# A change to a kernel

A Trainium2 kernel in raw Bass. Each change is traced through the code before it is run; then its result is given, and at the end why.

## The kernel

This version passes the check below. Parts that the changes do not touch are left out, as marked.

~~~python
from contextlib import ExitStack
import concourse.bass as bass
from concourse import mybir
ALU = mybir.AluOpType
ACT = mybir.ActivationFunctionType
AX = mybir.AxisListType
F32 = mybir.dt.float32
BF16 = mybir.dt.bfloat16
I32 = mybir.dt.int32
U32 = mybir.dt.uint32
ds = bass.ds
SP, PE = mybir.EngineType.SP, mybir.EngineType.PE
P = 128
MASKED = -1e30
EPS = 1e-5
SATURATED = 16.6355
UNROLL = 4
def bass_adaln_attention_moe(nc, x, wq, wk, wv, wo, gate_w, w_gate, w_up, w_down, ws_gate, ws_up,
                             ws_down, cond, w_mod, out):
    B, T, D = x.shape
    NE, _, M = w_gate.shape
    H, SINKS, WINDOW = 16, 4, 128
    DH = D // H
    SCALE = DH ** -0.5
    TOPK, ROUTE_SCALE = 2, 2.5
    C = D // P
    CH = H // C
    HG = H // 4
    TPB = T // P
    TILES = B * TPB
    GROUP = 4
    GPB = TPB // GROUP
    CAP = B * T // P + 1
    MAX_TILES = (B * T * TOPK - NE) // P + NE
    MAX_TILES += -MAX_TILES % UNROLL
    MIN_TILES = B * T * TOPK // P
    SURE = MIN_TILES + UNROLL
    SPARE = SURE + 2 * UNROLL - MIN_TILES
    TABLE = MAX_TILES + UNROLL
    ROWS = (NE * CAP + SPARE) * P
    NB = B * SINKS
    DA = DH + 1
    DX = D + 2
    NPAD = NE + SPARE
    HALVES = B * GPB
    SEG = HALVES * NE
    PER_HALF = GROUP * P * TOPK // P
    PART = GROUP // 2
    PARTS = HALVES + 1
    EARLY = 3 * UNROLL
    FULL_BY = 3
    EARLY_AT = HALVES - GPB
    TABLE_AT = 4
    assert ((FULL_BY + 1) * GROUP * P * TOPK - NE * (P - 1)) / P > EARLY - 1
    ROUND = 2.0 ** 23
    NR = NE + 2 * M
    assert WINDOW == P and D == 2 * P and M == P and H * SINKS == 64
    with ExitStack() as ctx:
        def sb(name, shape, dt=F32):
            return ctx.enter_context(nc.sbuf_tensor(name, shape, dt))
        def sem(name):
            return ctx.enter_context(nc.semaphore(name))
        slots = nc.dram_tensor("slots", (ROWS, DX), F32, kind="Internal").ap()
        ys = nc.dram_tensor("ys", (TOPK * B * T + NPAD * P, D), F32, kind="Internal").ap()
        mod_rows_out = nc.dram_tensor("mod_rows_out", (B, 4 * D), F32, kind="Internal").ap()
        bank = [ctx.enter_context(nc.psum_tensor(f"bank{i}", [P, 512], F32)) for i in range(8)]
# ... lines 67 to 104 left out
        GA, SB_, CB, GB = range(4)
        def normed(b, n):
            last = TPB - 2 if b == 0 else TPB - 1
            return (slice(0, 2), slice(2, last), slice(TPB - 1, TPB), slice(last, TPB - 1))[n]
        def norm_of(b, j):
            return 0 if j < 2 else 2 if j == TPB - 1 else 3 if b == 0 and j == TPB - 2 else 1
# ... lines 111 to 113 left out
        def scale_no(b, j):
            return b * (TPB - 1) + j
        def norm_no(b, n):
            return norms.index(f"{n}{b}") + 1
        PT_BANK = 6, 6, 4, 6, 5
        mod_bc = sb("mod_bc", [P, B * 4 * D])
        xs = sb("xs", [P, TILES * D])
        sm_stats = sb("sm_stats", [2 * NB, 6])
        sm_mv = sb("sm_mv", [2 * NB, 2])
# ... lines 123 to 140 left out
        HV = 8
# ... lines 142 to 168 left out
        sm_hrep = centred[:].rearrange("p a d -> p (a d)")
        sg = sb("sg", [P, UNROLL, M])
        act_sb = sb("act_sb", [P, UNROLL, M])
        act_t = sb("act_t", [P, UNROLL, P])
        logit = sb("logit", [P, TPB, NE])
        top_v = sb("top_v", [P, TPB, 8])
        top_i = sb("top_i", [P, TPB, 8], U32)
# ... lines 176 to 183 left out
        slot_i = sb("slot_i", [P, TOPK, TPB], I32)
        val_all = sb("val_all", [P, TOPK, TILES])
        e_neg = sb("e_neg", [P, TOPK * TILES])
        score = sb("score", [P, TOPK, TILES])
        total = sb("total", [P, TILES])
        w_tok = sb("w_tok", [P, TOPK * TILES])
        tile_no = sb("tile_no", [P, 1])
        ones_row = sb("ones_row", [P, SEG])
# ... lines 192 to 211 left out
        misc = sb("misc", [1, NE + 1], I32)
        xt = p_flat[:, 0:UNROLL * DX].rearrange("p (k d) -> p k d", d=DX)
        first_xt = [p_flat[:, n * DX:(n + 1) * DX] for n in range(H * P // DX)]
        first_xt += [wmod_flat[:, 12 * P + n * DX:12 * P + (n + 1) * DX] for n in range(EARLY - len(first_xt))]
        def xt_tile(t):
            return first_xt[t] if t < EARLY else xt[:, t % UNROLL, :]
        def xt_loads(t):
            return max(t // UNROLL + 1, EARLY // UNROLL) * 16
        pt_flat = pt_win[:].rearrange("p h n -> p (h n)")
        y_sb = [pt_flat[:, k * D:(k + 1) * D] for k in range(UNROLL)]
        y_more = sb("y_more", [P, UNROLL, D])
        y_sb += [y_more[:, k, :] for k in range(UNROLL)]
        row_i = sb("row_i", [P, SURE + UNROLL], I32)
        PAIR = 2
        PAIRS = TILES // PAIR
        AHEAD = 2 * (HALVES - 2) - 1
        got_mem = [h_flat[:, n * 1024:(n + 1) * 1024] for n in range(2)]
        got_mem += [wmod_flat[:, n * 1024:(n + 1) * 1024] for n in range(3)] + [pt_flat[:, 1024:2048]]
        RING = len(got_mem)
        got_mem = [got_mem[p % RING] for p in range(AHEAD)]
        got_mem += [w_gu[:, n * 1024:(n + 1) * 1024] for n in range(PAIRS - AHEAD)]
        got_pair = [m.rearrange("p (t n d) -> p t n d", t=PAIR, n=TOPK) for m in got_mem]
        LAG = 2 * UNROLL
        def half_loaded(h):
            started = lambda h: (h + 1) * PER_HALF + NE
            return started(h) if h >= FULL_BY else min(started(h) + EARLY, started(FULL_BY))
        def weigh_at(t):
            d, odd = divmod(t - half_loaded(0) - LAG - 2, 2)
            return d if d >= 0 and not odd and d < TILES else None
        KEEP = half_loaded(0) + 2 * LAG + UNROLL
        def first_bank(d):
            return bank[4] if d < HEAD else bank[d % 2]
        HEAD = sum(weigh_at(t) is not None for t in range(SURE))
        names = """
        ld_cond ld_wmod ld_small ld_wqk ld_wv ld_ws ld_exp pad_dmas
        const setup_ps cond_ready mod_rows mod_ready ld_wmod_rows ld_last
        col_ready mod_out mod_first mod_in sm_gate_sb
        sm_veps sm_rs sm_xnr sm_chain sm_hr sm_kqr sm_vr sm_ps sm_sub sm_exp sm_ptr
        sm_or sm_otr sm_done
        at_ch at_xn at_xnt at_h at_q at_k at_v at_qs at_ks at_vs at_log at_sub
        at_exp at_pt at_pts at_o at_on at_ot at_ots at_out at_x
        ln_ch ln_veps ln_rstd x_centred x_scaled h_cent h_ready wsd_ready
        tr_ps tr_sb gu_ps tanh_ready act_ch act_ready aps_ready act_t_sb y_ps y_added lg_ready top_ch rt_ch masks rank_ps
        rank_read slots_ready
        early_ready cnt_ps seg_ready seg_ps tb tables waited_apart e_ready part_ready both_ready gated_ready out_ready saved
        """.split()
        S = {n: sem(n) for n in names}
        COND_T, MOD_COLS, SMALL_T, MOD_GA_SB, MOD_CB_GB, SMALL_QK, SMALL_V, SMALL_GATE = range(1, 9)
        ld_x = [sem(f"ld_x{b}") for b in range(B)]
        (xt_in, ex_tr_ps, ex_ht, ex_gu_ps, ex_silu, ex_act_sb, ex_w, ex_y_ps, ex_y_sb, row_ready,
         y_out) = [
            [sem(f"{n}{k}") for k in range(UNROLL)] for n in """
            xt_in ex_tr_ps ex_ht ex_gu_ps ex_silu ex_act_sb ex_w ex_y_ps ex_y_sb row_ready
            y_out""".split()]
        four_out = [sem(f"four_out{n}") for n in range(2)]
        OWN = SURE - UNROLL - 1
        def y_out_sem(t):
            return y_out[t % UNROLL] if t >= OWN else four_out[t // UNROLL % 2]
        OWN_FOURS = SURE // UNROLL - 1
# ... lines 271 to 273 left out
        def got_sem(p):
            if p < AHEAD:
                return got_in[p % RING], 16 * PAIR * (p // RING + 1)
            if p == AHEAD:
                return got_late, 16 * PAIR
            return ld_x[p - AHEAD - 1], 32 + 16 * PAIR
        def got(d, n):
            return got_pair[d // PAIR][:, d % PAIR, n, :]
        def xcols(t):
            return xs[:, ds(t * D, D)]
        def part_no(half, lo=0):
            return half + (half == HALVES - 1 and lo > 0)
        def mbc(b, kind, n=1):
            return mod_bc[:, ds(b * (4 * D) + kind * D, n * D)]
        class Chain:
            def __init__(self, eng, s, i=0, per=0, at=0):
                self.eng, self.s, self.i, self.per, self.n = eng, s, i, per, at
            def done(self, ins, alone=False):
                ins.then_inc(self.s, 1)
                self.n += 1
                wait = wait_apart if alone else type(self.eng).wait_ge
                wait(self.eng, self.s, self.i * self.per + self.n)
        def wait_apart(eng, s, value):
            eng.wait_ge(s, value)
            if not isinstance(value, int):
                eng.sem_inc(S["waited_apart"], 1)
        def row_col(t):
            return t if t < SURE else SURE + t % UNROLL
        def pad_rows(j):
            return pads[:, 2 * j:2 * j + DX]
        def pad_experts(eng, engine, first):
            rows = nc.values_load_multi_w_load_instructions(
                misc[0:1, first:first + NE // 2], (engine,), min_val=0, max_val=ROWS - P,
                skip_runtime_bounds_check_because="a count of at most all tokens, on its expert's first row")[1]
            for j, row in enumerate(rows):
                eng.dma_start(slots[ds(row, P), :], pad_rows(first + j)).then_inc(S["pad_dmas"], 16)
        def tile_count(eng):
            eng.wait_ge(S["tables"], 3)
            owned = eng.value_load(misc[0:1, NE:NE + 1], min_val=1, max_val=MAX_TILES // UNROLL - 1 - OWN_FOURS)
            return owned, eng.snap(owned + 1)
        def table(engine, first, n, top):
            return nc.values_load_multi_w_load_instructions(
                tab[0:1, ds(first, n)], (engine,), min_val=0, max_val=top,
                skip_runtime_bounds_check_because="the experts' numbers and tiles are clamped where the table is made")[1]
        block = ctx.enter_context(nc.Block())
        @block.sync
        def _(sp):
# ... lines 321 to 330 left out
            def load_x(b):
                tiles = TPB - 1 if b == 0 else TPB
                sp.dma_start(xs[:, b * TPB * D:(b * TPB + tiles) * D].rearrange("p (j d) -> p j d", d=D),
                             x[b, 0:tiles * P, :].rearrange("(j p) d -> p j d", p=P)).then_inc(ld_x[b], 16)
# ... lines 335 to 366 left out
            def load(row, k, t=SURE):
                sp.dma_start(xt_tile(t) if t < EARLY else xt[:, k, :], slots[ds(row, P), :]).then_inc(xt_in[k], 16)
# ... lines 369 to 380 left out
            def load_rows(d):
                p, i = divmod(d, PAIR)
                if RING <= p < AHEAD:
                    sp.wait_ge(S["out_ready"], (p - RING + 1) * PAIR)
                sp.dma_start(got_pair[p][:, i], ys[d * TOPK * P:(d + 1) * TOPK * P, :]
                             .rearrange("(p n) d -> p n d", n=TOPK)).then_inc(got_sem(p)[0], 16)
            def save(t, n):
                sp.wait_ge(S["out_ready"], t + n)
                b, j = divmod(t, TPB)
                sp.dma_start(out[b, j * P:(j + n) * P, :].rearrange("(t p) d -> p t d", p=P),
                             xs[:, t * D:(t + n) * D].rearrange("p (t d) -> p t d", d=D)).then_inc(S["saved"], 16)
            def half_done(h):
                fours = half_loaded(h) // UNROLL
                tiles = range(fours * UNROLL)
                assert len(tiles) <= OWN + 1
                for n in range(2):
                    sp.wait_ge(four_out[n], 16 * sum(y_out_sem(t) is four_out[n] for t in tiles))
                if len(tiles) > OWN:
                    sp.wait_ge(y_out[OWN % UNROLL], 16)
# ... lines 400 to 433 left out
            for k in range(UNROLL):
                wait_apart(sp, y_out[k], (fours if k < UNROLL - 1 else fours + 1) * 16)
                wait_apart(sp, xt_in[k], sp.snap(fours + OWN_FOURS) * 16)
            for d in range(AHEAD * PAIR, TILES):
                load_rows(d)
            for t in range(kept, TILES - GROUP, PAIR):
                save(t, PAIR)
            for t in range(TILES - GROUP, TILES):
                save(t, 1)
            sp.wait_ge(S["saved"], 16 * (kept + (TILES - GROUP - kept) // PAIR + GROUP))
        @block.gpsimd
        def _(pool):
# ... lines 446 to 472 left out
            def last_norm(b):
                pool.wait_ge(S["ln_veps"], norm_no(b, "a"))
                pool.tensor_tensor(at_rs[:, 1:2], at_rs[:, 0:1], minus_half[:, 0:1], ALU.pow)\
                    .then_inc(S["ln_rstd"], 1)
# ... lines 477 to 490 left out
            c.done(pool.memset(pads[:, D:], -1.0))
            c.done(pool.iota(token2[:], pattern=[[2 * P, TILES]], base=0, channel_multiplier=2,
                             allow_small_or_imprecise_dtypes=True))
            c.done(pool.iota(pads[:, D::2], pattern=[[P, NPAD]], base=TOPK * B * T - 1, channel_multiplier=1,
# ... lines 495 to 505 left out
            def rsqrt(b, n):
                r = normed(b, n)
                pool.wait_ge(S["ln_veps"], norm_no(b, n))
                pool.tensor_tensor(rstd[:, r], veps[:, r], minus_half[:, r], ALU.pow).then_inc(S["ln_rstd"], 1)
            def scatter(j):
                for k in range(TOPK):
                    pool.indirect_dma_start(
                        out=slots, out_offset=bass.IndirectOffsetOnAxis(ap=slot_i[:, k, j:j + 1], axis=0),
                        in_=h_sb[:, j, :], in_offset=None).then_inc(scattered[j // 2], 16)
            def scale(b, j):
                pool.wait_ge(S["x_centred"], scale_no(b, j) + 1)
                pool.tensor_tensor(scaled[:, j, :], scaled[:, j, :], mbc(b, CB), ALU.mult).then_inc(S["x_scaled"], 1)
            rsqrt(0, 0)
            pool.wait_ge(S["ld_ws"], 48)
            pool.wait_ge(S["mod_first"], 16)
            scale(0, 0)
            scale(0, 1)
            for b in range(B):
                rsqrt(b, 1)
                scale(b, 2)
                scale(b, 3)
                if b > 0:
                    pool.wait_ge(S["slots_ready"], b * GPB)
                    scatter(GROUP)
                scale(b, 4)
                if b > 0:
                    scatter(GROUP + 1)
                    pool.wait_ge(S["y_ps"], b * TPB)
                pool.tensor_tensor(wsd_gated[:], wsd_sb[:], mbc(b, GB), ALU.mult).then_inc(S["wsd_ready"], 1)
                if b > 0:
                    scatter(GROUP + 2)
                scale(b, 5)
                if b > 0:
                    scatter(GROUP + 3)
                if b + 1 < B:
                    last_norm(b + 1)
                if b == 0:
                    rsqrt(b, 3)
                scale(b, 6)
                pool.wait_ge(S["slots_ready"], b * GPB + 1)
                scatter(0)
                scatter(1)
                if b + 1 < B:
                    rsqrt(b + 1, 0)
                rsqrt(b, 2)
                if b + 1 < B:
                    if b == 0:
                        pool.wait_ge(S["mod_in"], 16 * (B - 1))
                    scale(b + 1, 0)
                    scale(b + 1, 1)
                scatter(2)
                scatter(3)
            for part in range(HALVES - 1, PARTS):
                pool.wait_ge(S["slots_ready"], part + 1)
                for i in range(PART):
                    scatter(GROUP + (part - HALVES + 1) * PART + i)
            def put(col, y, done):
                pool.indirect_dma_start(out=ys, out_offset=bass.IndirectOffsetOnAxis(ap=row_i[:, col:col + 1], axis=0),
                                        in_=y_sb[y], in_offset=None).then_inc(done, 16)
            def add_out(d):
                pool.wait_ge(S["gated_ready"], d + 1)
                pool.tensor_tensor(xcols(d), xcols(d), got(d, 0), ALU.add).then_inc(S["out_ready"], 1)
            for t in range(SURE):
                pool.wait_ge(ex_y_sb[t % UNROLL], t // UNROLL + 1)
                put(row_col(t), t % (2 * UNROLL), y_out_sem(t))
# ... lines 571 to 575 left out
            with pool.Fori(1, fours) as owned:
                u = pool.snap(owned + OWN_FOURS)
                n = pool.snap(u + 1)
                for k in range(UNROLL):
                    wait_apart(pool, row_ready[k], n)
                    wait_apart(pool, ex_y_sb[k], n)
                    put(row_col(SURE + k), k, y_out[k])
            for d in range(sum(weigh_at(t - 2) is not None for t in range(SURE)), TILES):
                add_out(d)
        @block.scalar
        def _(act):
            copy = lambda o, i: act.activation(o, i, ACT.Copy)
            for cols, s in ((slice(0, 2 * D), "ld_wmod"), (slice(2 * D, 6 * D), "ld_wmod_rows")):
                act.dma_start(wmod_sb[:, :, cols], w_mod[:, cols].rearrange("(c p) n -> p c n", p=P)).then_inc(S[s], 16)
# ... lines 590 to 592 left out
            act.wait_ge(S["setup_ps"], COND_T)
            copy(cond_t[:].rearrange("p c b -> p (c b)"), bank[0][:, 0:C * B]).then_inc(S["cond_ready"], 1)
            act.wait_ge(S["const"], 3)
            act.activation(silu_first[:], minus_half[0:1, 0:1], ACT.Exp)
            for n, done in ((1, MOD_GA_SB), (2, MOD_CB_GB)):
                act.wait_ge(S["setup_ps"], done)
                copy(mod[:, n * 2 * D:(n + 1) * 2 * D], bank[4 + n][0:B, :]).then_inc(S["mod_rows"], 1)
            def small_probs():
                act.wait_ge(S["sm_ps"], 2)
                copy(sm_pt[:].rearrange("p b n -> p (b n)"), bank[2][0:H * SINKS, 0:B * NB]).then_inc(S["sm_ptr"], 1)
            def small_out_t():
                act.wait_ge(S["sm_ps"], 4)
                copy(sm_ot[:].rearrange("p c n -> p (c n)"), bank[3][:, 0:C * NB]).then_inc(S["sm_otr"], 1)
            def tanh(b, j):
                act.wait_ge(S["gu_ps"], b * TPB + j)
                act.activation(sg[:, (j - 1) % UNROLL, :], bank[1][:, NE:NE + M], ACT.Tanh, scale=0.5)\
                    .then_inc(S["tanh_ready"], 1)
            def act_copy(b, j):
                act.wait_ge(S["aps_ready"], b * TPB + j - 1)
                copy(act_t[:, (j - 2) % UNROLL, :], bank[2][:, 0:P]).then_inc(S["act_t_sb"], 1)
            def h_copy(b, j):
                act.wait_ge(S["tr_ps"], b * TPB + j + 1)
                copy(ht[:, j % UNROLL, :, :].rearrange("p c n -> p (c n)"), bank[0][:, 0:D]).then_inc(S["tr_sb"], 1)
            def at_exp(b, g):
                act.wait_ge(S["at_sub"], b * (HG + 1) + g + 1)
                if g == HG:
                    act.activation(p_sink[:], p_sink[:], ACT.Exp).then_inc(S["at_exp"], 1)
                    return
                for i in range(4):
                    h = 4 * g + i
                    last = act.activation(p_win[:, h, :], bank[4 + g % 2][:, i * P:(i + 1) * P], ACT.Exp, scale=SCALE,
                                          bias=less_max[:, h:h + 1])
                last.then_inc(S["at_exp"], 1)
            def at_probs(b, g):
                act.wait_ge(S["at_pt"], b * (HG + 1) + g + 1)
                if g < HG:
                    copy(pt_win[:, 4 * g:4 * g + 4, :].rearrange("p h n -> p (h n)"), bank[PT_BANK[g]][:])\
                        .then_inc(S["at_pts"], 1)
                else:
                    copy(pt_sink[:], bank[PT_BANK[g]][0:H * SINKS, 0:P]).then_inc(S["at_pts"], 1)
            def centre(b, j):
                act.wait_ge(S["ln_veps"], norm_no(b, norm_of(b, j)))
                if b > 0:
                    act.wait_ge(S["h_ready"], (b - 1) * TPB + j + 1)
                act.activation(scaled[:, j, :], xcols(b * TPB + j), ACT.Identity, bias=less_mean[:, j:j + 1])\
                    .then_inc(S["x_centred"], 1)
            def second_keys(b, heads):
                for i in heads:
                    last = act.activation(kt_bd[:, 1, i, :], bank[4][:, 2 * P:3 * P], ACT.Copy,
                                          scale=own_rows[:, i:i + 1])
                if i == CH - 1:
                    last.then_inc(S["at_qs"], 1)
            def queries(b):
                act.wait_ge(S["at_q"], b + 1)
                copy(qt[:].rearrange("p c n -> p (c n)"), bank[4][:, 0:D]).then_inc(S["at_qs"], 1)
            def own_values(b):
                act.wait_ge(S["at_v"], b + 1)
                copy(v_aug[:, :, 0:DH], bank[6][:, 0:D].rearrange("p (h s) -> p h s", s=DH))\
                    .then_inc(S["at_vs"], 1)
            act.wait_ge(S["const"], N_CONST)
# ... lines 653 to 658 left out
            act.wait_ge(S["setup_ps"], SMALL_GATE)
            copy(sm_ga[:], bank[1][0:NB, 0:D]).then_inc(S["sm_gate_sb"], 1)
            act.wait_ge(S["sm_sub"], 1)
            act.activation(sm_p[:], sm_p[:], ACT.Exp, scale=SCALE).then_inc(S["sm_exp"], 1)
            for b in range(B):
                if b > 0:
# ... lines 665 to 708 left out
                act.wait_ge(S["at_ot"], b + 1)
                copy(o_t[:].rearrange("p c n -> p (c n)"), bank[6][:, 0:D]).then_inc(S["at_ots"], 1)
                if b + 1 < B:
                    centre(b + 1, 0)
# ... lines 713 to 724 left out
            def ex_h(k, n):
                act.wait_ge(ex_tr_ps[k], n)
                copy(ht[:, k, :, :].rearrange("p c n -> p (c n)"), bank[k % 2][:, 0:D]).then_inc(ex_ht[k], 1)
            def ex_y(k, n, y):
                act.wait_ge(ex_y_ps[k], n)
                copy(y_sb[y], bank[6 + k % 2][:, 0:D]).then_inc(ex_y_sb[k], 1)
            def four_stored(t):
                if t % UNROLL == 0 and t >= 2 * UNROLL:
                    act.wait_ge(four_out[t // UNROLL % 2], t // (2 * UNROLL) * UNROLL * 16)
            def ex_s(k, n):
                act.wait_ge(ex_gu_ps[k], n)
                act.activation(sg[:, k, :], bank[2 + k % 2][:, 0:P], ACT.Silu).then_inc(ex_silu[k], 1)
            def weigh(d):
                act.wait_ge(*got_sem(d // PAIR))
                if d > 0:
                    act.wait_ge(S["both_ready"], d if d < HEAD else d - 1)
                act.activation(first_bank(d)[:, 0:D], got(d, 0), ACT.Copy, scale=w_tok[:, d:d + 1])\
                    .then_inc(S["part_ready"], 1)
            ex_h(0, 1)
            act.wait_ge(S["tables"], 1)
            act.activation(e_neg[:], val_all[:].rearrange("p k t -> p (k t)"), ACT.Exp, scale=-1.0)\
                .then_inc(S["e_ready"], 1)
            act.activation(silu_first[:], ones_row[0:1, 0:1], ACT.Silu)
# ... lines 748 to 777 left out
        def _(pe):
            mm = nc.tensor.matmul
            def transpose(o, i):
                n = i.shape[0]
                return nc.tensor.transpose(o, i, ident[0:n, 0:n])
            def at_tr(b):
                pe.wait_ge(S["at_xn"], b + 1)
                for k in range(C):
                    last = transpose(bank[7][:, k * P:(k + 1) * P], at_xn_sb[:, k * P:(k + 1) * P])
                last.then_inc(S["at_xnt"], 1)
            def at_qkv(b):
                pe.wait_ge(S["at_h"], b * C + C)
                for w, c, o, s in ((wk_sb, 0, bank[5][:, 0:P], "at_k"), (wq_sb, 0, bank[4][:, 0:P], None),
                                   (wq_sb, 1, bank[4][:, P:2 * P], None), (wk_sb, 1, bank[4][:, 2 * P:3 * P], "at_q")):
                    for k in range(C):
                        last = mm(o, w[:, k, c * P:(c + 1) * P], at_ht[:, k, :], start=(k == 0), stop=(k == C - 1))
                    if s:
                        last.then_inc(S[s], 1)
                for k in range(C):
                    last = mm(bank[6][:, 0:D], at_ht[:, k, :], wv_sb[:, k, :], start=(k == 0), stop=(k == C - 1))
                last.then_inc(S["at_v"], 1)
# ... lines 799 to 858 left out
            def small_probs_t():
                pe.wait_ge(S["sm_exp"], 1)
                for b in range(B):
                    last = transpose(bank[2][0:H * SINKS, b * NB:(b + 1) * NB],
                                     sm_p[:, b, :, :].rearrange("q h k -> q (h k)"))
                last.then_inc(S["sm_ps"], 1)
            def small_values():
                pe.wait_ge(S["sm_ptr"], 1)
                pe.wait_ge(S["sm_vr"], B + 1)
                for b in range(B):
                    last = mm(bank[3][0:NB, 0:H * DA], sm_pt[:, b, :], sink_v[:, b * H * DA:(b + 1) * H * DA],
                              start=(b == 0), stop=(b == B - 1))
                last.then_inc(S["sm_ps"], 1)
            def small_out_t():
                pe.wait_ge(S["sm_or"], 1)
                for k in range(C):
                    last = transpose(bank[3][:, k * NB:(k + 1) * NB],
                                     sm_o[:].rearrange("q h s -> q (h s)")[:, k * P:(k + 1) * P])
                last.then_inc(S["sm_ps"], 1)
            def small_project():
                pe.wait_ge(S["sm_otr"], 1)
                for k in range(C):
                    last = mm(bank[3][0:NB, 0:D], sm_ot[:, k, :], wo_sb[:, k, :], start=(k == 0), stop=(k == C - 1))
                last.then_inc(S["sm_ps"], 1)
            def at_sinks(b):
                pe.wait_ge(S["at_qs"], b * 2 + 1)
                for c in range(C):
                    last = mm(bank[7][:, c * CH * SINKS:(c + 1) * CH * SINKS], qt[:, c, :],
                              sink_kt[:, c, :, ds(b * SINKS, SINKS)], start=True, stop=True)
                last.then_inc(S["at_log"], 1)
            def at_logits(b, g):
                o = bank[4 + g % 2][:]
                if g >= 2:
                    pe.wait_ge(S["at_exp"], b * (HG + 1) + g - 1)
                if g == 0:
                    pe.wait_ge(S["at_ks"], b + 1)
                    pe.wait_ge(S["at_qs"], b * 2 + 2)
                mm(o, ident_b[:], causal_b[:].unsqueeze(1).to_broadcast([P, 4, P]), start=True, stop=False,
                   skip_group_check=True)
                c, i = divmod(4 * g, CH)
                mm(o, qt[:, c, :], kt_bd[:, c, i:i + 4, :].rearrange("p i n -> p (i n)"), start=False, stop=True,
                   skip_group_check=True).then_inc(S["at_log"], 1)
            def at_probs_t(b, g):
                (wait_apart if g == HG else type(pe).wait_ge)(pe, S["at_exp"], b * (HG + 1) + g + 1)
                if g in (1, 3):
                    pe.wait_ge(S["at_pts"], b * (HG + 1) + (g + 1) // 2)
                if g == HG:
                    transpose(bank[PT_BANK[g]][0:H * SINKS, 0:P], p_sink[:].rearrange("q h k -> q (h k)"))\
                        .then_inc(S["at_pt"], 1)
                    return
                for i in range(4):
                    last = transpose(bank[PT_BANK[g]][:, i * P:(i + 1) * P], p_win[:, 4 * g + i, :])
                last.then_inc(S["at_pt"], 1)
# ... lines 912 to 924 left out
            def at_out_t(b):
                pe.wait_ge(S["at_on"], b + 1)
                for k in range(C):
                    last = transpose(bank[6][:, k * P:(k + 1) * P],
                                     o_n[:].rearrange("q h s -> q (h s)")[:, k * P:(k + 1) * P])
                last.then_inc(S["at_ot"], 1)
            def at_project(b):
                pe.wait_ge(S["at_ots"], b + 1)
                for k in range(C):
                    last = mm(bank[5][:, 0:D], o_t[:, k, :], wo_sb[:, k, :], start=(k == 0), stop=(k == C - 1))
                last.then_inc(S["at_out"], 1)
            def tr(b, j):
                pe.wait_ge(S["h_ready"], b * TPB + j + 1)
                for k in range(C):
                    last = transpose(bank[0][:, k * P:(k + 1) * P], h_sb[:, j, k * P:(k + 1) * P])
                last.then_inc(S["tr_ps"], 1)
            def gate_up(b, j, first=False):
                pe.wait_ge(S["tr_sb"], b * TPB + j)
                if not first or j >= 2:
                    pe.wait_ge(S["act_ready"], b * TPB + j - 1)
                    pe.wait_ge(S["lg_ready"], b * TPB + j - 1)
                for k in range(C):
                    last = mm(bank[1][:, 0:NR], ht[:, (j - 1) % UNROLL, k, :], w_route[:, k, :],
                              start=(k == 0), stop=(k == C - 1))
                last.then_inc(S["gu_ps"], 1)
            def act_tr(b, j, first=False):
                pe.wait_ge(S["act_ready"], b * TPB + j - 1)
                if not first or j >= 3:
                    pe.wait_ge(S["act_t_sb"], b * TPB + j - 2)
                transpose(bank[2][:, 0:P], act_sb[:, (j - 2) % UNROLL, :]).then_inc(S["aps_ready"], 1)
            def down(b, j, first=False, part=None):
                pe.wait_ge(S["act_t_sb"], b * TPB + j - 2)
                if part is not None:
                    pe.wait_ge(S["rank_read"], part + 1)
                if j == 3:
                    pe.wait_ge(S["wsd_ready"], b + 1)
                if not first or j >= 4:
                    pe.wait_ge(S["y_added"], b * TPB + j - 3)
                if j == 2:
                    pe.wait_ge(S["rank_read"], b * GPB)
                mm(bank[3][:, 0:D], act_t[:, (j - 3) % UNROLL, :], wsd_gated[:], start=True, stop=True)\
                    .then_inc(S["y_ps"], 1)
            def rank(half, lo, hi, added):
                pe.wait_ge(S["masks"], part_no(half, lo) + 1)
                pe.wait_ge(S["y_added"], added)
                o = bank[3][:, D + lo * NE:D + hi * NE]
                mm(o, ones_b[:], counted_b[:, half, :].unsqueeze(1).to_broadcast([P, hi - lo, NE]), start=True,
# ... lines 972 to 979 left out
                if half == EARLY_AT:
                    last = mm(bank[3][:, D + GROUP * NE:D + (GROUP + 1) * NE], ones_b[:], counted_b[:, FULL_BY + 1, :],
                              start=True, stop=True, skip_group_check=True)
                last.then_inc(S["rank_ps"], 1)
            for b in range(B):
                if b > 0:
# ... lines 986 to 1052 left out
            def ex_tr(k, n, t=None):
                pe.wait_ge(xt_in[k], n * 16 if t is None else xt_loads(t))
                x = xt[:, k, :] if t is None else xt_tile(t)
                for c in range(C):
                    last = transpose(bank[k % 2][:, c * P:(c + 1) * P], x[:, c * P:(c + 1) * P])
                last.then_inc(ex_tr_ps[k], 1)
            gate_up(B, 0)
            rank(HALVES - 1, 0, PART, TILES - 3)
            act_tr(B, 0)
            down(B, 0, part=HALVES - 1)
            act_tr(B, 1)
            pe.wait_ge(S["early_ready"], 1)
            e = table(PE, 0, UNROLL, (NE - 1) * 2 * M)
            ex_tr(0, 1, 0)
            rank(HALVES - 1, PART, GROUP, TILES - 2)
            pe.wait_ge(S["rt_ch"], RT_CH * HALVES + RT_PAIR - AFTER_COUNTED)
            mm(bank[5][:, 0:SEG], ones_b[:], counted_b[:, 1:, :].rearrange("p l e -> p (l e)"), start=True, stop=True)\
                .then_inc(S["cnt_ps"], 1)
            down(B, 1, part=HALVES)
            pe.wait_ge(S["lg_ready"], TILES)
            pe.wait_ge(S["act_t_sb"], TILES)
            pe.wait_ge(S["ld_exp"], 16 * (2 * C + 1))
            def ex_gu(k, n, first=False):
                pe.wait_ge(ex_ht[k], n)
                if first:
                    pe.wait_ge(ex_w[k], 1)
                for half in range(2):
                    for c in range(C):
                        last = mm(bank[2 + k % 2][:, half * P:(half + 1) * P],
                                  w_now[:, k, c, half * M:(half + 1) * M],
                                  ht[:, k, c, :], start=(c == 0), stop=(c == C - 1))
                last.then_inc(ex_gu_ps[k], 1)
            def ex_dn(k, e, n, ahead=False):
                pe.wait_ge(ex_act_sb[k], n)
                if ahead:
                    pe.wait_ge(ex_y_sb[(k - 2) % UNROLL], n if k >= 2 else n - 1)
                mm(bank[6 + k % 2][:, 0:D], act_t[:, k, :], w_dn[:, ds(e, D)], start=True, stop=True)\
                    .then_inc(ex_y_ps[k], 1)
            for t in range(SURE):
# ... lines 1092 to 1094 left out
                if t == 1:
                    pe.wait_ge(S["y_added"], TILES)
                ex_gu(k, n, t < 2)
                if t == 0:
# ... lines 1099 to 1126 left out
        def _(dve):
# ... lines 1128 to 1130 left out
            def at_norm(b, at):
                at.done(v.bn_stats(at_stats[:], xcols(b * TPB + TPB - 1)), alone=True)
                at.done(v.bn_aggr(at_mv[:], at_stats[:]))
                v.tensor_scalar(at_rs[:, 0:1], at_mv[:, 1:2], EPS, None, ALU.add).then_inc(S["ln_veps"], 1)
            def at_xn(b):
                dve.wait_ge(S["ln_rstd"], norm_no(b, "a"))
                v.tensor_scalar(at_xn_sb[:], xcols(b * TPB + TPB - 1), at_mv[:, 0:1], at_rs[:, 1:2], ALU.subtract,
                                ALU.mult).then_inc(S["at_xn"], 1)
            def at_modulate(b):
                dve.wait_ge(S["at_xnt"], b + 1)
                for k in range(C):
                    v.tensor_scalar(at_ht[:, k, :], bank[7][:, k * P:(k + 1) * P],
                                    mod_col[:, ds(b + (C + k) * B, 1)], mod_col[:, ds(b + k * B, 1)],
                                    ALU.mult, ALU.add).then_inc(S["at_h"], 1)
            def at_keys(b):
                dve.wait_ge(S["at_k"], b + 1)
                v.tensor_tensor(kt_bd[:, 0, :, :], bank[5][:, 0:P].unsqueeze(1).to_broadcast([P, CH, P]),
                                own_rows[:].unsqueeze(2).to_broadcast([P, CH, P]), ALU.mult).then_inc(S["at_ks"], 1)
            def at_sink_max(b, at):
                dve.wait_ge(S["at_log"], b * (HG + 1) + 1)
                at.done(v.tensor_reduce(m_sink[:], ls, AX.X, ALU.max))
                at.done(v.tensor_scalar(less_sink[:], m_sink[:], -SCALE, None, ALU.mult))
            def at_less_max(b, g, at):
                dve.wait_ge(S["at_log"], b * (HG + 1) + g + 2)
                hs = slice(4 * g, 4 * g + 4)
                at.done(v.tensor_reduce(m_win[:, hs], lws[g], AX.X, ALU.max))
                v.scalar_tensor_tensor(less_max[:, hs], m_win[:, hs], -SCALE, less_sink[:, hs], ALU.mult, ALU.min)\
                    .then_inc(S["at_sub"], 1)
            def at_sinks_less_max(b):
                wait_apart(dve, S["at_sub"], b * (HG + 1) + HG)
                v.scalar_tensor_tensor(p_sink[:], ls, SCALE, less_max[:].unsqueeze(2).to_broadcast([P, H, SINKS]),
                                       ALU.mult, ALU.add)\
                    .then_inc(S["at_sub"], 1)
            def at_normalise(b, at):
                dve.wait_ge(S["at_o"], b + 1)
                ob = bank[7][:, 0:H * DA].rearrange("q (h s) -> q h s", h=H)
                at.done(v.reciprocal(rden[:], ob[:, :, DH]))
                v.tensor_tensor(o_n[:], ob[:, :, 0:DH], rden[:].unsqueeze(2).to_broadcast([P, H, DH]), ALU.mult)\
                    .then_inc(S["at_on"], 1)
            def at_add(b, at):
                dve.wait_ge(S["at_out"], b + 1)
                at.done(v.tensor_tensor(o_g[:], bank[5][:, 0:D], mbc(b, GA), ALU.mult))
                tail = xcols(b * TPB + TPB - 1)
                v.tensor_tensor(tail, tail, o_g[:], ALU.add).then_inc(S["at_x"], 1)
# ... lines 1175 to 1193 left out
                    v.scalar_tensor_tensor(centred[:, 0, :], xcols(b * TPB + j), mv[:, j, 0:1], mbc(b, CB),
                                           ALU.subtract, ALU.mult).then_inc(S["h_cent"], 1)
                if not first:
                    dve.wait_ge(scattered[j // 2], b * (2 * 16 * TOPK))
                if j == TPB - 1:
                    wait_apart(dve, S["h_cent"], b + 1)
                else:
                    dve.wait_ge(S["x_scaled"], scale_no(b, j) + 1)
                v.scalar_tensor_tensor(h_sb[:, j, 0:D], scaled[:, j, :] if j < TPB - 1 else centred[:, 0, :],
                                       rstd[:, j:j + 1], mbc(b, SB_), ALU.mult, ALU.add).then_inc(S["h_ready"], 1)
            def activation(b, j):
                k = (j - 1) % TPB
                dve.wait_ge(S["tanh_ready"], b * TPB + j)
                v.scalar_tensor_tensor(act_sb[:, k % UNROLL, :], sg[:, k % UNROLL, :], 1.0, bank[1][:, NE + M:NR],
                                       ALU.add, ALU.mult).then_inc(S["act_ch"], 1)
                v.tensor_scalar(logit[:, k, :], bank[1][:, 0:NE], SATURATED, None, ALU.min)\
                    .then_inc(S["lg_ready"], 1)
                wait_apart(dve, S["act_ch"], b * TPB + j)
                v.scalar_tensor_tensor(act_sb[:, k % UNROLL, :], bank[1][:, NE:NE + M], 0.5,
                                       act_sb[:, k % UNROLL, :], ALU.mult, ALU.mult).then_inc(S["act_ready"], 1)
                wait_apart(dve, S["lg_ready"], b * TPB + j)
                v.max(top_v[:, k, :], logit[:, k, :]).then_inc(S["top_ch"], 1)
                wait_apart(dve, S["top_ch"], b * (2 * TPB) + 2 * j - 1)
                v.max_index(top_i[:, k, :], top_v[:, k, :], logit[:, k, :]).then_inc(S["top_ch"], 1)
            def add_y(b, j):
                dve.wait_ge(S["y_ps"], b * TPB + j - 2)
                x = xcols(b * TPB + j - 3)
                v.tensor_tensor(x, x, bank[3][:, 0:D], ALU.add).then_inc(S["y_added"], 1)
            rt = Chain(dve, S["rt_ch"])
            def chosen(half, lo=0, hi=GROUP):
                b, g = divmod(half, GPB)
                n, part = hi - lo, part_no(half, lo)
                first = half * GROUP + lo
                r = slice(g * GROUP + lo, g * GROUP + hi)
                dve.wait_ge(S["top_ch"], 2 * (half * GROUP + hi))
                rt.done(v.tensor_copy(top_if[:, lo:hi, :], top_i[:, r, 0:TOPK]))
                rt.done(v.tensor_tensor(hot[:, :, lo:hi, :],
# ... lines 1231 to 1233 left out
                v.tensor_tensor(mask_b[:, lo:hi, :], hot[:, 0, lo:hi, :], hot[:, 1, lo:hi, :], ALU.add)\
                    .then_inc(S["masks"], 1)
                for col, src in ((D, token2[:, ds(first, n)]), (D + 1, top_if[:, lo:hi, 0])):
                    v.tensor_copy(h_sb[:, r, col], src).then_inc(S["rt_ch"], 1)
                    rt.n += 1
                v.tensor_copy(val_all[:, :, ds(first, n)], top_v[:, r, 0:TOPK].rearrange("p t k -> p k t"))\
                    .then_inc(S["rt_ch"], 1)
                rt.n += 1
                if hi == GROUP:
                    dve.wait_ge(S["masks"], part + 1)
                    rt.done(v.tensor_reduce(mask_sum[:], mask_b[:].rearrange("p t e -> p e t"), AX.X, ALU.add))
                    rt.done(v.tensor_tensor(counted_b[:, half + 1, :], counted_b[:, half, :], mask_sum[:], ALU.add))
            def ranked(half, lo=0, hi=GROUP):
                n, part = hi - lo, part_no(half, lo)
                dve.wait_ge(S["rank_ps"], part + 1)
                if half == EARLY_AT:
                    rt_done = v.tensor_scalar(full_c, bank[3][:, D + GROUP * NE:D + (GROUP + 1) * NE], 1.0 / P,
                                              -(P - 1) / (2.0 * P), ALU.mult, ALU.add)
                    rt_done.then_inc(S["tb"], 1)
                v.tensor_tensor(place[:, lo:hi, :], bank[3][:, D + lo * NE:D + hi * NE].rearrange("p (t e) -> p t e", e=NE),
                                expert_row[:].unsqueeze(1).to_broadcast([P, n, NE]), ALU.add)\
                    .then_inc(S["rank_read"], 1)
            def placed(half, lo=0, hi=GROUP):
                g, n, part = half % GPB, hi - lo, part_no(half, lo)
                dve.wait_ge(S["rank_read"], part + 1)
                rt.done(v.tensor_tensor(at_place[:, :, lo:hi, :],
                                        place[:, lo:hi, :].unsqueeze(1).to_broadcast([P, TOPK, n, NE]),
                                        hot[:, :, lo:hi, :], ALU.mult))
                rt.done(v.tensor_reduce(slot_f[:, :, lo:hi], at_place[:, :, lo:hi, :], AX.X, ALU.add))
                v.tensor_copy(slot_i[:, :, g * GROUP + lo:g * GROUP + hi], slot_f[:, :, lo:hi])\
                    .then_inc(S["slots_ready"], 1)
# ... lines 1265 to 1282 left out
            def by_batch(cols):
                return cols.unsqueeze(1).unsqueeze(3).to_broadcast([P, 2, B, SINKS])
# ... lines 1285 to 1336 left out
            def small_normalise():
                dve.wait_ge(S["sm_ps"], 3)
                so = bank[3][0:NB, 0:H * DA].rearrange("q (h s) -> q h s", h=H)
                ch.done(v.reciprocal(sm_r[:], so[:, :, DH]))
                v.tensor_tensor(sm_o[:], so[:, :, 0:DH], sm_r[:].unsqueeze(2).to_broadcast([NB, H, DH]), ALU.mult)\
                    .then_inc(S["sm_or"], 1)
            def small_add():
                dve.wait_ge(S["sm_ps"], 5)
                dve.wait_ge(S["sm_gate_sb"], 1)
                ch.done(v.tensor_tensor(sm_x1, bank[3][0:NB, 0:D], sm_ga[:], ALU.mult))
                v.tensor_tensor(sm_x1, sm_x1, sm_q, ALU.add).then_inc(S["sm_done"], 1)
# ... lines 1348 to 1425 left out
            DVEE = mybir.EngineType.DVE
            def ex_weights(k, e):
                return v.tensor_copy(w_now[:, k, :, :],
                                     w_gu[:].rearrange("p (c n) -> p c n", c=C)[:, :, ds(e, 2 * M)])
            for b in range(B):
# ... lines 1431 to 1448 left out
                if not first:
                    dve.wait_ge(S["y_ps"], b * TPB - 1)
                    ranked(b * GPB - 1)
                h_tile(b, 2, first)
# ... lines 1453 to 1522 left out
            def token_weights():
                dve.wait_ge(S["e_ready"], 1)
                sc = score[:].rearrange("p k t -> p (k t)")
                tb.done(v.tensor_scalar(e_neg[:], e_neg[:], 1.0, None, ALU.add))
                tb.done(v.reciprocal(sc, e_neg[:]))
                tb.done(v.tensor_tensor(total[:], score[:, 0, :], score[:, 1, :], ALU.add))
                tb.done(v.tensor_scalar(total[:], total[:], 1e-20, None, ALU.add))
                tb.done(v.reciprocal(total[:], total[:]))
                for n in range(TOPK):
                    tb.done(v.scalar_tensor_tensor(w_tok[:, n * TILES:(n + 1) * TILES], score[:, n, :], ROUTE_SCALE,
                                                  total[:], ALU.mult, ALU.mult))
            def ex_act(k, n):
                dve.wait_ge(ex_silu[k], n)
                v.tensor_tensor(act_t[:, k, :], bank[2 + k % 2][:, P:2 * P], sg[:, k, :], ALU.mult)\
                    .then_inc(ex_act_sb[k], 1)
            def rows(t, col, k, n):
                dve.wait_ge(ex_tr_ps[k], n)
                x = xt_tile(t) if isinstance(t, int) else xt[:, k, :]
                v.scalar_tensor_tensor(row_i[:, col:col + 1], x[:, D + 1:DX], tile_e[:, ds(t, 1)], x[:, D:D + 1],
                                       ALU.not_equal, ALU.add).then_inc(row_ready[k], 1)
            def both(d):
                dve.wait_ge(S["part_ready"], d + 1)
                v.scalar_tensor_tensor(bank[5][:, d % 2 * D:(d % 2 + 1) * D], got(d, 1), w_tok[:, d + TILES:d + TILES + 1],
                                       first_bank(d)[:, 0:D], ALU.mult, ALU.add).then_inc(S["both_ready"], 1)
            def gated(d):
                dve.wait_ge(S["both_ready"], d + 1)
                v.tensor_tensor(got(d, 0), bank[5][:, d % 2 * D:(d % 2 + 1) * D], mbc(d // TPB, GB), ALU.mult)\
                    .then_inc(S["gated_ready"], 1)
            def loop_rows(u, k, n):
                wait_apart(dve, y_out[k], (owned if k < UNROLL - 1 else owned + 1) * 16)
                rows(u * UNROLL + k, row_col(SURE + k), k, n)
# ... lines 1554 to 1592 left out
N_CONST = 33
RT_CH = 9
RT_PAIR = 7
AFTER_COUNTED = 2
_INS = ["L0_attn_x", "L0_attn_Wq", "L0_attn_Wk", "L0_attn_Wv", "L0_attn_Wo", "L0_ffn_gate_w", "L0_ffn_w_gate",
        "L0_ffn_w_up", "L0_ffn_w_down", "L0_ffn_ws_gate", "L0_ffn_ws_up", "L0_ffn_ws_down", "L0_c", "L0_wmod"]
_OUTS = [((4, 1024, 256), "float32")]
def kernel(**inputs):
# ... lines 1601 to 1606 left out
    for name in _INS:
        a = _np.ascontiguousarray(inputs[name])
        arrays[f"in_{name}_dram"] = a
        args.append(nc.dram_tensor(f"in_{name}_dram", a.shape, _mybir.dt.from_np(a.dtype), kind="ExternalInput").ap())
    for i, (shape, dtype) in enumerate(_OUTS):
        dt = _mybir.dt.from_np(_np.dtype(dtype))
        args.append(nc.dram_tensor(f"out_{i}_dram", shape, dt, kind="ExternalOutput").ap())
# ... lines 1614 to 1618 left out
~~~

## The check

Each version is built for the chip and then run in the instruction-level simulator with its race detector on. The run must end, and the outputs must be finite and agree with the reference within bounds. A version can fail by a data race, a semaphore race, a deadlock, NaN or inf, wrong values, a read of memory that it has not written, or a refusal by the build. The simulator fills memory that was never written with NaN and refuses most reads of bytes that still belong to an earlier tile.

## Change 1, to the kernel above

~~~diff
--- before.py
+++ after.py
@@ -221,6 +221,8 @@
         y_sb = [pt_flat[:, k * D:(k + 1) * D] for k in range(UNROLL)]
         y_more = sb("y_more", [P, UNROLL, D])
         y_sb += [y_more[:, k, :] for k in range(UNROLL)]
+        lg_gate = y_more[:].rearrange("p k d -> p (k d)")[:, 0:UNROLL * (NE + M)]
+        lg_gate = lg_gate.rearrange("p (k n) -> p k n", k=UNROLL)
         row_i = sb("row_i", [P, SURE + UNROLL], I32)
         PAIR = 2
         PAIRS = TILES // PAIR
@@ -251,7 +253,7 @@
         at_ch at_xn at_xnt at_h at_q at_k at_v at_qs at_ks at_vs at_log at_sub
         at_exp at_pt at_pts at_o at_on at_ot at_ots at_out at_x
         ln_ch ln_veps ln_rstd x_centred x_scaled h_cent h_ready wsd_ready
-        tr_ps tr_sb gu_ps tanh_ready act_ch act_ready aps_ready act_t_sb y_ps y_added lg_ready top_ch rt_ch masks rank_ps
+        tr_ps tr_sb gu_ps tanh_ready gate_read up_read act_ready aps_ready act_t_sb y_ps y_added lg_ready top_ch rt_ch masks rank_ps
         rank_read slots_ready
         early_ready cnt_ps seg_ready seg_ps tb tables waited_apart e_ready part_ready both_ready gated_ready out_ready saved
         """.split()
@@ -515,6 +517,12 @@
             def scale(b, j):
                 pool.wait_ge(S["x_centred"], scale_no(b, j) + 1)
                 pool.tensor_tensor(scaled[:, j, :], scaled[:, j, :], mbc(b, CB), ALU.mult).then_inc(S["x_scaled"], 1)
+            def gate_act(b, j):
+                pool.wait_ge(S["up_read"], b * TPB + j)
+                pool.wait_ge(S["gate_read"], b * TPB + j)
+                k = (j - 1) % UNROLL
+                pool.tensor_tensor(act_sb[:, k, :], act_sb[:, k, :], lg_gate[:, k, NE:], ALU.mult)\
+                    .then_inc(S["act_ready"], 1)
             rsqrt(0, 0)
             pool.wait_ge(S["ld_ws"], 48)
             pool.wait_ge(S["mod_first"], 16)
@@ -524,10 +532,12 @@
                 rsqrt(b, 1)
                 scale(b, 2)
                 scale(b, 3)
+                gate_act(b, 1)
                 if b > 0:
                     pool.wait_ge(S["slots_ready"], b * GPB)
                     scatter(GROUP)
                 scale(b, 4)
+                gate_act(b, 2)
                 if b > 0:
                     scatter(GROUP + 1)
                     pool.wait_ge(S["y_ps"], b * TPB)
@@ -535,8 +545,10 @@
                 if b > 0:
                     scatter(GROUP + 2)
                 scale(b, 5)
+                gate_act(b, 3)
                 if b > 0:
                     scatter(GROUP + 3)
+                gate_act(b, 4)
                 if b + 1 < B:
                     last_norm(b + 1)
                 if b == 0:
@@ -544,9 +556,11 @@
                 scale(b, 6)
                 pool.wait_ge(S["slots_ready"], b * GPB + 1)
                 scatter(0)
+                gate_act(b, 5)
                 scatter(1)
                 if b + 1 < B:
                     rsqrt(b + 1, 0)
+                gate_act(b, 6)
                 rsqrt(b, 2)
                 if b + 1 < B:
                     if b == 0:
@@ -554,7 +568,9 @@
                     scale(b + 1, 0)
                     scale(b + 1, 1)
                 scatter(2)
+                gate_act(b, 7)
                 scatter(3)
+                gate_act(b + 1, 0)
             for part in range(HALVES - 1, PARTS):
                 pool.wait_ge(S["slots_ready"], part + 1)
                 for i in range(PART):
@@ -607,9 +623,11 @@
                 act.wait_ge(S["gu_ps"], b * TPB + j)
                 act.activation(sg[:, (j - 1) % UNROLL, :], bank[1][:, NE:NE + M], ACT.Tanh, scale=0.5)\
                     .then_inc(S["tanh_ready"], 1)
+                copy(lg_gate[:, (j - 1) % UNROLL, :], bank[1][:, 0:NE + M]).then_inc(S["gate_read"], 1)
             def act_copy(b, j):
                 act.wait_ge(S["aps_ready"], b * TPB + j - 1)
-                copy(act_t[:, (j - 2) % UNROLL, :], bank[2][:, 0:P]).then_inc(S["act_t_sb"], 1)
+                act.activation(act_t[:, (j - 2) % UNROLL, :], bank[2][:, 0:P], ACT.Copy, scale=0.5)\
+                    .then_inc(S["act_t_sb"], 1)
             def h_copy(b, j):
                 act.wait_ge(S["tr_ps"], b * TPB + j + 1)
                 copy(ht[:, j % UNROLL, :, :].rearrange("p c n -> p (c n)"), bank[0][:, 0:D]).then_inc(S["tr_sb"], 1)
@@ -941,8 +959,8 @@
             def gate_up(b, j, first=False):
                 pe.wait_ge(S["tr_sb"], b * TPB + j)
                 if not first or j >= 2:
-                    pe.wait_ge(S["act_ready"], b * TPB + j - 1)
-                    pe.wait_ge(S["lg_ready"], b * TPB + j - 1)
+                    pe.wait_ge(S["up_read"], b * TPB + j - 1)
+                    pe.wait_ge(S["gate_read"], b * TPB + j - 1)
                 for k in range(C):
                     last = mm(bank[1][:, 0:NR], ht[:, (j - 1) % UNROLL, k, :], w_route[:, k, :],
                               start=(k == 0), stop=(k == C - 1))
@@ -1069,7 +1087,6 @@
             mm(bank[5][:, 0:SEG], ones_b[:], counted_b[:, 1:, :].rearrange("p l e -> p (l e)"), start=True, stop=True)\
                 .then_inc(S["cnt_ps"], 1)
             down(B, 1, part=HALVES)
-            pe.wait_ge(S["lg_ready"], TILES)
             pe.wait_ge(S["act_t_sb"], TILES)
             pe.wait_ge(S["ld_exp"], 16 * (2 * C + 1))
             def ex_gu(k, n, first=False):
@@ -1205,12 +1222,10 @@
                 k = (j - 1) % TPB
                 dve.wait_ge(S["tanh_ready"], b * TPB + j)
                 v.scalar_tensor_tensor(act_sb[:, k % UNROLL, :], sg[:, k % UNROLL, :], 1.0, bank[1][:, NE + M:NR],
-                                       ALU.add, ALU.mult).then_inc(S["act_ch"], 1)
-                v.tensor_scalar(logit[:, k, :], bank[1][:, 0:NE], SATURATED, None, ALU.min)\
+                                       ALU.add, ALU.mult).then_inc(S["up_read"], 1)
+                dve.wait_ge(S["gate_read"], b * TPB + j)
+                v.tensor_scalar(logit[:, k, :], lg_gate[:, k % UNROLL, 0:NE], SATURATED, None, ALU.min)\
                     .then_inc(S["lg_ready"], 1)
-                wait_apart(dve, S["act_ch"], b * TPB + j)
-                v.scalar_tensor_tensor(act_sb[:, k % UNROLL, :], bank[1][:, NE:NE + M], 0.5,
-                                       act_sb[:, k % UNROLL, :], ALU.mult, ALU.mult).then_inc(S["act_ready"], 1)
                 wait_apart(dve, S["lg_ready"], b * TPB + j)
                 v.max(top_v[:, k, :], logit[:, k, :]).then_inc(S["top_ch"], 1)
                 wait_apart(dve, S["top_ch"], b * (2 * TPB) + 2 * j - 1)
~~~

### Trace

1. The hunks in order.
- `lg_gate` is a new view of `y_more`, shape [P, 4, NE+M].
- Semaphore `act_ch` is replaced by `gate_read` and `up_read`.
- Pool gains `gate_act`, which multiplies `act_sb` by the gate columns of `lg_gate` and increments `act_ready`. It is called eight times per batch.
- Act `tanh` gains a copy of `bank[1][:, 0:NE + M]` into `lg_gate`, incrementing `gate_read`.
- `act_copy` now scales by 0.5.
- PE `gate_up` waits on `up_read` and `gate_read` in place of `act_ready` and `lg_ready`.
- The PE wait `lg_ready >= TILES` is removed.
- DVE `activation` increments `up_read`, takes the logits from `lg_gate`, and drops the third op, which incremented `act_ready`.

2. Numbers. B=4, T=1024, D=256, TPB=8, TILES=32, M=128, GPB=2. NE is not printed. The view needs 4·(NE+128) ≤ 1024 words, which holds for NE ≤ 128. `bank[5][:, 0:SEG]` with SEG = 8·NE must fit 512 columns, so NE ≤ 64. No SBUF is added, and there is one more semaphore net. All operands of `gate_act` are in SBUF, so they are legal for Pool.

3. Arithmetic. The old value was gate·0.5·((tanh+1)·up). The new value is ((tanh+1)·up)·gate, then transposed, then ×0.5 in `act_copy`. The product is the same. The expert loop writes `act_t` through `ex_act`, which is untouched.

4. Counts. `gate_act(b, 1..7)` and `gate_act(b + 1, 0)` wait for 8b+1 up to 8b+8. For b=0 that is 1..8 and for b=3 it is 25..32, so `act_ready` reaches 32 as before. The slot is `(j - 1) % UNROLL`. For j=0 Python gives 3. DVE has k=(−1)%8=7 and 7%4=3, which agrees. Act's slot is also `(j - 1) % UNROLL`.

5. The readers of `bank[1]` for step n = b·8+j. PE writes `bank[1][:, 0:NR]` and increments `gu_ps` to n. On Act:
- `act.wait_ge(S["gu_ps"], n)`.
- Tanh reads `bank[1][:, NE:NE + M]`, `.then_inc(S["tanh_ready"], 1)`.
- The new `copy(lg_gate[...], bank[1][:, 0:NE + M]).then_inc(S["gate_read"], 1)` follows immediately.

On DVE:
- `dve.wait_ge(S["tanh_ready"], n)`.
- `scalar_tensor_tensor(act_sb..., bank[1][:, NE + M:NR], ...)` reads the same bank on all 128 partitions.
- Only after that op comes `dve.wait_ge(S["gate_read"], n)`.

6. Is Act's copy ordered against DVE's read of the up columns? In the old code Act's last access to `bank[1]` was the tanh, so `tanh_ready` handed the whole bank to DVE. Now `tanh_ready` fires when the tanh completes, and two instructions are released at that moment: Act's copy, next in its queue with no wait, and DVE's op. Act does not wait on `up_read`. DVE's wait on `gate_read` stands after its PSUM read. The wait for step n−1 (`gate_read >= n-1`) covers only the previous copy. At n=1, DVE starts at `tanh_ready` = 1 while `gate_read` = 0 and the first copy is starting. The same holds at n=16 and at n=32. The left-out main loops cannot place a wait between these printed neighbours on Act, nor inside `activation`. A wait ahead of `activation` on DVE could not name the new semaphore `gate_read`, since the diff shows every use of it.

7. Does it matter that both accesses are reads of disjoint columns, 0:NE+M against NE+M:NR? NR = NE+256 ≤ 320 fp32 values, all within one 2 KiB bank. The Trainium skill, "PSUM — Partial Sum Buffer", states that two different engines on one bank × quadrant collide. It includes a ScalarE read with a VectorE read and disjoint columns, with an error status and wrong data for the readers, and says to guard by bank, not by address. Both accesses span all four quadrants. This is an unordered PSUM bank conflict on every step, first at b=0, j=1.

8. The PE overwrite of `bank[1]`. `gate_up` at step n waits `up_read >= n-1` and `gate_read >= n-1`. The bank's readers are the tanh, the copy and DVE's first op. The last two are waited on directly. The tanh is covered because DVE's op waited on `tanh_ready`. This suspicion closes on those two waits.

9. Reuse of `act_sb` slot k. DVE's write at step n must follow Pool's write and PE's `act_tr` read from step n−4. The path runs from DVE through `tanh_ready` n and `gu_ps` n to PE. On PE, `act_tr` waits `act_ready >= b*TPB + j - 1` for earlier steps. The tail order `gate_up(B, 0)`, `act_tr(B, 0)` shows the transposes lagging by about one or two steps, within the depth of four. The main PE loop is left out, so the order is not fully shown.

10. Reuse of `lg_gate` slot k. The copy at step n overwrites what Pool and DVE read at step n−4.
- DVE's logit read at n−4 was followed by `wait_apart(dve, S["lg_ready"], ...)`, before `up_read` n−1, which `gate_up` n waits on. That closes it.
- Pool's read at n−4 ends at `act_ready` n−4, which PE has waited on in `act_tr` if the lag of step 9 holds.

11. Aliasing with `y_more`. `ex_y` writes `y_sb[4..7]` in the expert phase. It follows `ex_y_ps`, which comes after `pe.wait_ge(S["act_t_sb"], TILES)`. That implies `act_ready` = 32, so Pool's last read is done. DVE's last logit read precedes `ex_act` in DVE's stream, with the `lg_ready` wait between them, and `ex_dn` waits `ex_act_sb`. The alias is ordered.

12. The removed `lg_ready >= TILES` wait guarded PE's later writes to `bank[1]` by `ex_tr`. `act_t_sb >= 32` implies `act_ready` 32, which implies `up_read` and `gate_read` 32. That covers every reader of the bank.

13. Deadlock through Pool. `gate_act(b, j)` now blocks Pool ahead of later `scale`, `scatter` and `rsqrt` calls. `gate_act(0, 1)` needs tile 0 only, with `scale` 0..3 already issued. `gate_act(b, 7)` needs `h_ready` of tile 6, and `scale(b, 6)` and `rsqrt(b, 3)` come earlier. `gate_act(b + 1, 0)` needs tile 7 after `rsqrt(b, 2)`, which is also earlier. The DVE, Act and PE main loops are left out, so a cycle is neither shown nor excluded.

14. Weighing. Counts, slots, arithmetic, operand legality and the write-after-read guards hold on the printed lines. One fault is shown. Act's new copy and DVE's read of `bank[1]` are both released by `tanh_ready` with nothing ordering them, from the first tile on. It would be met before any possible Pool cycle later in batch 0. The remaining doubt is whether the detector flags two reads on one bank. The forecast is a PSUM bank conflict reported as a data race.

Verdict before the run: it fails with a data race (chance of passing: 12 in 100).

### Result

The version failed with a data race.

~~~text
PsumBankConflict: PSUM bank conflict (core 0): DVE READ(bank1) and the earlier Activation READ(bank1) both use PSUM bank 1, partitions 0-31, and nothing orders them: the earlier instruction is Activation instruction #28 and engine DVE is only synchronized with Activation instructions through #27.
Prior Instruction I-1892 : ACT Activation out=[dt.float32@y_more_set:[[1024, 128], [1, 144]]] in=[dt.float32@bank1_set:[[512, 128], [1, 144]], 0, 1, 0] func=ActivationFunctionType.Copy  update:S[gate_read]++1
Current Instruction I-5179 : DVE TensorScalarPtr wait:S[tanh_ready]>=1 out=[dt.float32@act_sb_set:[[512, 128], [1, 128]]] in=[dt.float32@sg_set:[[512, 128], [1, 128]], 1, dt.float32@bank1_set+144:[[512, 128], [1, 128]]] op0=AluOpType.add reverse0=False op1=AluOpType.mult reverse1=False apply_transpose=False is_tensor_scalar_addr=False is_scalar_tensor_tensor=True is_tensor_tensor_scan=False negate_second_output=False  update:S[up_read]++1
~~~

## Trying a fix

Steps 5 to 7 found it: I-1892 is the copy that raises `gate_read`, I-5179 the DVE op waiting only for `tanh_ready` >= 1, both on bank 1. DVE must wait for `gate_read` before its bank read; Act's copy already follows unconditionally, so this adds no cycle.

~~~diff
--- before.py
+++ after.py
@@ -1222,7 +1222,7 @@
                 k = (j - 1) % TPB
                 dve.wait_ge(S["tanh_ready"], b * TPB + j)
+                dve.wait_ge(S["gate_read"], b * TPB + j)
                 v.scalar_tensor_tensor(act_sb[:, k % UNROLL, :], sg[:, k % UNROLL, :], 1.0, bank[1][:, NE + M:NR],
                                        ALU.add, ALU.mult).then_inc(S["up_read"], 1)
-                dve.wait_ge(S["gate_read"], b * TPB + j)
                 v.tensor_scalar(logit[:, k, :], lg_gate[:, k % UNROLL, 0:NE], SATURATED, None, ALU.min)\
                     .then_inc(S["lg_ready"], 1)
~~~

With both waits ahead of DVE's op, the tanh and the copy have finished with `bank[1]`, and `gate_up` starts the next step only after `up_read` and `gate_read`. Counts and memory stay the same. The remaining risk was hidden by the first fault: `gate_act` may close a cycle on Pool around `slots_ready`, or a slot may be reused too early in the left-out loops. The printed lags make either unlikely. Chance of passing: 82 in 100.

The patched version passed the check.

The run confirms that the moved `gate_read` wait closes the bank conflict and that no second fault hid behind it in the simulator; the patched version was not run on a chip. The patch cures the fault and keeps the whole change. It gives up only the overlap of Act's copy with DVE's bank read, the conflict itself. Act could instead wait for `up_read` before its copy. The forecast's lags rest partly on left-out loops.

## Why change 1 failed

The rule comes from the Trainium skill, "PSUM — Partial Sum Buffer": two engines on one bank × quadrant collide, reads against reads and disjoint columns included. In the original kernel the tanh was Act's last access to `bank[1]` in each step, so `tanh_ready` protected DVE's read. A chip would be harmed too where the two reads overlap in time, with an error status and wrong data for colliding readers.

The trace in hindsight. Steps 6 and 7 decided it and hold, naming the exact pair at the first step. Two others are loosely worded. Step 13's `rsqrt(b, 3)` is issued only for b = 0; in later batches `rsqrt(b, 1)` covers tile 6. Step 14 says that `tanh_ready` releases both accesses, but the copy carries no wait and only follows the tanh in Act's queue. The message settles step 14's doubt: the detector flags two reads of disjoint columns on one bank. Its 144 columns also fix NE = 16, so NR = 272, inside step 7's bound of 320. Steps 9, 10 (the Pool half) and 13 rested on left-out main loops. The patched version keeps the `gate_act` calls unchanged and passed, so the simulator met neither a Pool cycle nor a slot race there.

To carry over. When a change adds a PSUM access on an engine after the instruction whose increment hands the bank to another engine, check that the new access is ordered against the other engine's, either by a wait there that covers the new last access or by a wait ahead of the new access. Disjoint columns and read-only access do not exempt a shared bank × quadrant.
